# A change to a kernel

A Trainium2 kernel in raw Bass. Each change is traced through the code before it is run; then its result is given, and at the end why.

## The inputs

From the reference program:

~~~python
kernel_name = 'mk_prb_d1_jaxref_r4_85c1eb'
~~~

The reference program's inputs, by name, type and shape:

~~~text
L0_attn_x: float32 [4, 512, 512]
L0_attn_w_in: float32 [512, 2320]
L0_attn_conv_w: float32 [1280, 4]
L0_attn_conv_b: float32 [1280]
L0_attn_dt_bias: float32 [16]
L0_attn_A_log: float32 [16]
L0_attn_D: float32 [16]
L0_attn_norm_w: float32 [1024]
L0_attn_w_out: float32 [1024, 512]
L0_ffn_W1: float32 [2048, 512]
L0_ffn_W2: float32 [512, 2048]
L0_ffn_W3: float32 [2048, 512]
~~~

## The kernel

This version passes the check below. Parts that the changes do not touch are left out, as marked.

~~~python
import numpy as np
import concourse.bass as bass
from concourse import mybir
from contextlib import ExitStack
FP32, FP16, BF16, I32 = mybir.dt.float32, mybir.dt.float16, mybir.dt.bfloat16, mybir.dt.int32
ALU, ACT, AX = mybir.AluOpType, mybir.ActivationFunctionType, mybir.AxisListType
P = 128
NB, L, D = 4, 512, 512
KD = D // P
E, NH, HD, NS = 1024, 16, 64, 128
QE = E // P
CONV = E + 2 * NS
MC, MZ = CONV // P, E // P
TAPS = 4
NC = L // P
HF = 2048
JF = HF // P
EPS = 1e-5
HID = 2.0 ** -24
XS = 1024.0
NT = MC + MZ + 2 * JF
PARTS, W2R = 5, 4
AHEAD = 3
FREE_BANK = 3
DT = 2 * E + 2 * NS
B_TILE, C_TILE = QE, QE + 1
CONV_ORDER = [B_TILE, C_TILE] + list(range(QE))
G0 = 4
N_FRONT = MC + MZ
G1_PIECES = ((4, 8), (8, 12), (12, 16), (16, 18))
RING = (("1", 0), ("3", 0), ("1", 1), ("3", 1), ("1", 2), ("3", 2), ("1", 3), ("3", 3))
NRING = 5
RING_AT = {key: n for n, key in enumerate(RING)}
KC = 4
RAWS = 6
RAW_LEAD = 8
FIRST = ("B G1S C C0 DT C1 Z0 SUM C2 KA0 Z1 C3 K0 KA1 Z2 WOL C4 K1 KA2 Z3 C5 K2 KA3 Z4 C6 K3 KS Z5 C7 Z6 E0 Z7 F0 F1 "
         "A0").split()
FRONT = "CZCCZCZCZCZCPCZCZCPZ"
FIRST_AT = ([("WOQ", q, q // 2 + 1) for q in range(8)] + [("WOS", 0, 6)] + [("WOH", q, q // 2 + 7) for q in range(8)] +
            [("XL", 0, 14), ("HL", 0, 28), ("W2S", 0, 29)] +
            [("F", m, 4 * (m // 2) - 2 + m % 2) for m in range(2, JF)] + [("H", j, 30 + j) for j in range(JF)])
STEP_AT = {
    "T": (3, 7, 17, 26),
    "X": (3, 11, 18, 29),
    "S": (6, 12, 20, 27),
    "R": (8, 16, 24, 35),
    "E": (None, 6, 14, 22),
    "Y": (6, 14, 22, 32),
    "N": (8, 16, 24, 34),
    "Q": (8, 16, 24, 34),
    "V": (10, 18, 26, 36),
    "W": (12, 20, 28, 38),
}
PREP_AT = {"LN": 35, "XT": 40, "DT": 41, "SUM": 48}
def first_front():
    tokens = []
    for t in FIRST:
        head = t if t in ("G1S", "KS") or not t[-1].isdigit() else t[:-1]
        i = 0 if head == t else int(t[-1])
        tokens.append(("C", B_TILE) if t == "B" else ("C", C_TILE) if t == "C" else (head, i))
    return tokens
def make_schedule(b):
    tiles = [(k, j) for j in range(JF) for k in "AU"] + [("G", j) for j in range(JF)]
# ... lines 65 to 85 left out
    for at, _, item in sorted(steps):
        seq += tiles[n:at]
        n = max(n, at)
        seq.append(item)
    return seq + tiles[n:] + [("OUT", 0)]
WEIGHTS, EVICTED = ("C", "Z", "A", "U"), ("C", "Z", "A", "U", "H")
SCHEDULES = [make_schedule(b) for b in range(NB)]
STREAMS = [[key for key in s if key[0] in WEIGHTS] for s in SCHEDULES]
POS = [{key: n for n, key in enumerate(s)} for s in STREAMS]
LAST = SCHEDULES[NB - 1]
assert all(s == STREAMS[1] for s in STREAMS[1:])
def make_evictions():
    order = [(b, key) for b, s in enumerate(SCHEDULES) for key in s if key[0] in EVICTED]
    return {k: n for n, k in enumerate(order)}
EVICTION = make_evictions()
def make_banks(b):
    users = [key for key in SCHEDULES[b] if key[0] in WEIGHTS + ("F",)]
    return {key: ((4 + n, None) if n < 2 else ((n - 2) % 3, users[n - 3] if n >= 5 else None))
            for n, key in enumerate(users)}
BANKS = [make_banks(b) for b in range(NB)]
def make_tanhs(b):
    stream, keys = STREAMS[b], []
    for n, key in enumerate(stream):
        keys += [key] * (key[0] in "ZA") + [stream[n - 1]] * (n > 0 and stream[n - 1][0] == "C")
    return keys
TANH_KEYS = [make_tanhs(b) for b in range(NB)]
TANH = [{key: n for n, key in enumerate(keys)} for keys in TANH_KEYS]
NTANH = len(TANH[0])
C_ORDER = {i: n for n, i in enumerate(CONV_ORDER)}
class Signal:
    def __init__(self, sem, per_batch, start):
        self.sem, self.per_batch, self.start = sem, per_batch, start
    def at(self, nb, i):
        assert nb * self.per_batch + self.start + i >= 0
        return nb * self.per_batch + (self.start + i + 1)
class Steps:
    def __init__(self, sem):
        self.sem, self.n = sem, 0
    def step(self, ins):
        ins.then_inc(self.sem, 1)
        self.n += 1
        return self.n
def build(nc, x, w_in, w_dt, w1, w3, w2, w_out, conv_w, conv_b, dt_bias, a_log, d_cols, norm_w, consts, out):
    w2_mid = nc.dram_tensor("w2_mid", (P, JF, D), FP32, kind="Internal").ap()
    w2_parts = nc.dram_tensor("w2_parts", (JF, P, 2 * D), FP16, kind="Internal").ap()
    w_parts = nc.dram_tensor("w_parts", (NT, P, 2 * KD * P), FP16, kind="Internal").ap()
    cs_rows = nc.dram_tensor("cs_rows", (NB, NC, NH, P), FP32, kind="Internal").ap()
    ecs_rows = nc.dram_tensor("ecs_rows", (NB, NC, NH, P), FP32, kind="Internal").ap()
    ctx = ExitStack()
    with ctx:
        def sb(name, shape, dt=FP32):
            return ctx.enter_context(nc.sbuf_tensor(name, shape, dt))
        def sem(name):
            return ctx.enter_context(nc.semaphore(name))
        con = sb("con", [P, 4 * P])
        ident, tri_le, tri_gt, ones = (con[:, i * P:(i + 1) * P] for i in range(4))
# ... lines 142 to 155 left out
        pool_mark, first = sb("pool_mark", [P, 1]), sb("first", [P, 1])
# ... lines 157 to 160 left out
        used = [0]
        def view(words, dt=FP32):
            a = arena[:, used[0]:used[0] + words]
            used[0] += words
            return a if dt == FP32 else a.bitcast(dt)
        def cut(v, n):
            return v.rearrange("p (a b) -> p a b", a=n)
        def at(start, words):
            return arena[:, start:start + words]
        hid_at = used[0]
        hid_hi, hid_lo = cut(view(JF * L // 2, FP16), JF), cut(view(JF * L // 2, FP16), JF)
        XT = cut(view(MC * L), MC)
        gz = cut(view(MZ * L), MZ)
        csbc_at = used[0]
        csbc, Eb = cut(view(NH * P), NH), cut(view(NH * P), NH)
        Xdt_at = used[0]
        Xdt, Xdec, ecsb, state, t1, XD, y = (view(E) for _ in range(7))
        Bs, Gm = view(P), view(P)
        sqr, small = view(P), view(8)
        ssum, ytot, yhalf, yscl, yinv, nv, nr, ntmp = (small[:, i:i + 1] for i in range(8))
        row = view(1)
        w2_junk = view(D // 2, BF16)
        yh = cut(view(E // 2, FP16), QE)
        yl_at = used[0]
        yl = cut(view(E // 2, FP16), QE)
        raw_at = used[0]
        raw = [cut(view(KD * P), KD) for _ in range(2)]
        parts = [view(KD * P, FP16) for _ in range(PARTS)]
        part_hi = [cut(v[:, 0:KD * P], KD) for v in parts]
        part_lo = [cut(v[:, KD * P:2 * KD * P], KD) for v in parts]
        tb = [view(L) for _ in range(2)]
        acc_at = used[0]
        acc = [view(L) for _ in range(2)]
        hs_at = used[0]
        hs = [view(L) for _ in range(2)]
        w2s_at = used[0]
        w2s = [cut(view(D, FP16), 2) for _ in range(W2R)]
        xraw_at = used[0]
        xraw = cut(view(NC * D), NC)
        racc_at = used[0]
        racc = cut(view(NC * D), NC)
        xr_at = used[0]
        xr = [view(D) for _ in range(2)]
        W4 = NC * NH
        dr, de, du, dl, dm, dtv, av, cs_s, dec, tot = (view(W4) for _ in range(10))
        csT, ecsT = view(L)[0:NH, :], view(L)[0:NH, :]
        st = cut(view(NC * 6), NC)
        mv = cut(view(NC * 2), NC)
        lv, lr, lt, lm = (view(NC) for _ in range(4))
        rstd, nmr, rp1, nmr_cur, rp1_cur = (view(NC) for _ in range(5))
        assert used[0] <= arena_words
        TILE = KD * P
        CHUNK = 4 * TILE
        staged = at(hid_at, 2 * G0 * TILE + 8 * TILE).rearrange("p (n c) -> p n c", c=TILE)
        ring = [at(csbc_at, CHUNK), at(csbc_at + CHUNK, CHUNK)] + [at(Xdt_at + k * CHUNK, CHUNK) for k in range(3)]
        spare_at = Xdt_at + 3 * CHUNK
        ones16 = at(spare_at, P // 2).bitcast(BF16)
        wdt_raw = cut(at(spare_at + P // 2, KD * NH), KD)
        assert P // 2 + KD * NH <= E
        sq_act = at(xr_at, CHUNK // 2).bitcast(BF16)
        sq_pool = at(hs_at, CHUNK // 2).bitcast(BF16)
# ... lines 222 to 227 left out
        def front_raw(p):
            return raw[p] if p < 2 else staged[:, p - 2, :].rearrange("p (k m) -> p k m", k=KD)
        def raw_tile(p):
            return front_raw(p) if p < N_FRONT else raws[(p - N_FRONT) % RAWS]
        ps = ctx.enter_context(nc.psum_tensor("ps", [P, 8 * L], FP32))
        def bank(i, n=1):
            return ps[:, i * L:(i + n) * L]
# ... lines 235 to 247 left out
        d_xraw, d_cst, d_csbc, d_ecsb, d_out = sem("d_xraw"), sem("d_cst"), sem("d_csbc"), sem("d_ecsb"), sem("d_out")
# ... lines 249 to 260 left out
        def signal(name, per_batch, start=0):
            signals.append(Signal(sem(name), per_batch, start))
            return signals[-1]
# ... lines 264 to 273 left out
        ffn_evac = signal("ffn_evac", NC, NC)
        pe_x = signal("pe_x", NC)
        pe_b = signal("pe_b", NC)
        pe_g = signal("pe_g", NC)
        pe_off = signal("pe_off", NC - 1)
        pe_state = signal("pe_state", NC - 1)
        pe_diag = signal("pe_diag", NC, 1)
        pe_tot = signal("pe_tot", NC)
        pe_mean = signal("pe_mean", NC)
        pe_wout = signal("pe_wout", NC, 1)
        gm_ok = signal("gm_ok", NC)
        xdt_ok = signal("xdt_ok", NC)
        bs_ok = signal("bs_ok", NC)
        xd_ok = signal("xd_ok", NC)
        xdec_ok = signal("xdec_ok", NC - 1)
        esub_ok = signal("esub_ok", NC, 1)
        emin_ok = signal("emin_ok", NC)
        eexp_ok = signal("eexp_ok", NC)
        m_ok = signal("m_ok", NC)
        t1_ok = signal("t1_ok", NC - 1, 1)
        t2_ok = signal("t2_ok", NC - 1)
        state0_ok = signal("state0_ok", 1)
        sdec_ok = signal("sdec_ok", NC - 2)
        state_ok = signal("state_ok", NC - 2)
        diag_read = signal("diag_read", NC, 1)
        ygate_ok = signal("ygate_ok", NC)
        sq_ok = signal("sq_ok", NC)
        sqr_ok = signal("sqr_ok", NC)
        mean_read = signal("mean_read", NC)
        yscl_ok = signal("yscl_ok", NC)
        yh_ok = signal("yh_ok", NC)
        yl_ok = signal("yl_ok", NC)
        mamba_evac = signal("mamba_evac", NC, 1)
# ... lines 307 to 318 left out
        pe_cst = signal("pe_cst", 1)
        sums_ok = signal("sums_ok", 1)
        cst_ok = signal("cst_ok", 1)
        ecst_ok = signal("ecst_ok", 1)
        dve_steps, act_steps = sem("dve_steps"), sem("act_steps")
        N_PAR = 6
        def evicted(b, key):
            return evac.at(0, EVICTION[b, key])
        def weight_tile(key):
            kind, i = key
            return w1[i] if kind == "A" else w3[i]
        def group(p):
            return IN0 if p < G0 else IN1 if p < N_FRONT else W13
        def tile_bank(b, key):
            return bank(BANKS[b][key][0])
        def out_bank(c):
            return (bank(FREE_BANK), bank(FREE_BANK)) if c < NC - 1 else (bank(5), bank(5))
        block = ctx.enter_context(nc.Block())
        def load_raw(sp, p):
            q = p - N_FRONT
            if q >= RAWS:
                sp.wait_ge(w_lo.sem, w_lo.at(0, p - RAWS))
            elif q < 2:
                sp.wait_ge(w_lo.sem, w_lo.at(0, q))
            sp.dma_start(raws[q % RAWS].rearrange("p k m -> p (k m)"), weight_tile(STREAMS[0][p])).then_inc(d_raw[q % RAWS], 16)
        def load_w2_raw(sp, k):
            sp.wait_ge(w_lo.sem, w_lo.at(0, G0 - 2 + JF // 2 + k))
            for m in (2 * k, 2 * k + 1):
                sp.dma_start(w2_raw[m], w2[m]).then_inc(d_w2r[k], 16)
        def load_h(sp, j):
            if j >= W2R:
                sp.wait_ge(h_done, j - W2R + 1)
            sp.dma_start(h_raw[j % W2R], w2_mid[:, j, :]).then_inc(d_h[j % W2R], 16)
        def store_parts(sp, p):
            sp.wait_ge(w_lo.sem, w_lo.at(0, p))
            sp.dma_start(w_parts[POS[1][STREAMS[0][p]]], parts[p % PARTS]).then_inc(d_wst[p % PARTS], 16)
        def load_parts(sp, g):
            sp.wait_ge(tile_done.sem, tile_done.at(0, g - PARTS))
            if g < NT + PARTS:
                first = POS[0][STREAMS[1][g - NT]]
                sp.wait_ge(d_wst[g % PARTS], (NT // PARTS) * 16)
                sp.wait_ge(d_wst[first % PARTS], (first // PARTS + 1) * 16)
            sp.dma_start(parts[g % PARTS], w_parts[g % NT]).then_inc(d_parts[g % PARTS], 16)
        def load_w2(sp, b, j):
            sp.wait_ge(w2_used.sem, w2_used.at(b, j - W2R))
            sp.dma_start(w2s[j % W2R], w2_parts[j].rearrange("p (a d) -> p a d", a=2)).then_inc(d_w2s[j % W2R], 16)
        def load_ring(sp, n):
            what, k = RING[n]
            if n >= NRING:
                before, kb = RING[n - NRING]
                if before == "1":
                    sp.wait_ge(k_act, kb + 1)
                else:
                    sp.wait_ge(k_pool, 4 * (kb + 1))
            src = {"1": w1, "3": w3}[what]
            sp.dma_start(ring[n % NRING].rearrange("p (n c) -> p n c", n=4),
                         src[4 * k:4 * k + 4].rearrange("n p c -> p n c")).then_inc(d_ring[n % NRING], 16)
        @block.sync
        def _(sp):
# ... lines 378 to 392 left out
            for b in range(NB):
                for kind, i in SCHEDULES[b]:
# ... lines 395 to 397 left out
                            store_parts(sp, p + 1)
                        if b == 0 and 0 <= p + 1 - (G0 - 2 + JF // 2) < JF // 2:
                            load_w2_raw(sp, p + 1 - (G0 - 2 + JF // 2))
                        if b == 0 and N_FRONT <= p + RAW_LEAD < NT:
                            load_raw(sp, p + RAW_LEAD)
                        g = b * NT + p + PARTS - 1
                        if NT <= g < NB * NT:
                            load_parts(sp, g)
                    if kind == "K":
                        for n in range(NRING + 2 * i, min(NRING + 2 * i + 2, len(RING))):
                            load_ring(sp, n)
                    elif kind == "F":
                        sp.wait_ge(f_out_ok, i + 1)
                        sp.dma_start(w2_mid[i * 8:(i + 1) * 8].rearrange("a j d -> (a j) d"), w2m[i % 2]).then_inc(d_mid[i % 2], 16)
                    elif kind == "HL":
                        sp.wait_ge(esub_ok.sem, esub_ok.at(0, NC - 1))
                        for s in range(2):
                            sp.wait_ge(d_mid[s], 16 * (JF // 2))
                        for j in range(W2R):
                            load_h(sp, j)
                    elif kind == "H":
                        if i + W2R < JF:
                            load_h(sp, i + W2R)
                        sp.wait_ge(evac.sem, evicted(0, (kind, i)))
                        sp.dma_start(w2_parts[i].rearrange("p (a d) -> p a d", a=2), w2s[i % W2R]).then_inc(d_w2st[i % W2R], 16)
                    elif kind == "WOL":
                        sp.wait_ge(pe_xt.sem, pe_xt.at(0, NC - 1))
                        sp.dma_start(wo_raw, w_out.rearrange("(q p) d -> p q d", p=P)).then_inc(d_wo, 16)
                    elif kind == "XL":
                        if b == 0:
                            sp.wait_ge(wo_l, QE)
# ... lines 429 to 442 left out
        def three(out_ap, lhs, rhs, n):
            for i in range(n):
                for s, (a, c) in enumerate(((0, 0), (0, 1), (1, 0))):
                    ins = nc.tensor.matmul(out_ap, lhs(i, a), rhs(i, c), start=(i == 0 and s == 0),
                                           stop=(i == n - 1 and s == 2))
            return ins
        def xt_bank(nb, t):
            return bank(6 + t % 2) if nb else bank(4 + t)
        def pe_transposes(pe, nb, quarters=range(NC)):
            for t in quarters:
                pe.wait_ge(xn_ok.sem, xn_ok.at(nb, t))
                if t >= 2 and nb > 0:
                    pe.wait_ge(xl_ok.sem, xl_ok.at(nb, t - 2))
                for k in range(KD):
                    ins = nc.tensor.transpose(xt_bank(nb, t)[:, k * P:(k + 1) * P], xraw[:, t, k * P:(k + 1) * P], ident)
                ins.then_inc(pe_xt.sem, 1)
        def pe_dt_proj(pe, nb):
            if nb == 0:
                pe.wait_ge(wdt_l, 1)
            pe.wait_ge(xl_ok.sem, xl_ok.at(nb, NC - 1))
            xs, ws = (xh, xl), (wdt_hi, wdt_lo)
            for t in range(NC):
                ins = three(bank(6)[:, t * NH:(t + 1) * NH], lambda k, a: xs[a][:, k, t * P:(t + 1) * P],
                            lambda k, c: ws[c][:, k, :], KD)
            ins.then_inc(pe_dt.sem, 1)
        def pe_cumsums(pe, nb):
            pe.wait_ge(dt_a.sem, dt_a.at(nb, 0))
            nc.tensor.matmul(bank(7)[:, 0:W4], tri_le, av, start=True, stop=True)
            nc.tensor.matmul(bank(7)[:, W4:2 * W4], tri_gt, av, start=True, stop=True)
            nc.tensor.matmul(bank(7)[:, 2 * W4:3 * W4], ones, av, start=True, stop=True).then_inc(pe_sums.sem, 1)
            for t in range(NC):
                ins = nc.tensor.matmul(bank(6)[0:NH, t * P:(t + 1) * P], av[:, t * NH:(t + 1) * NH], tri_le,
                                       start=True, stop=True)
            ins.then_inc(pe_cst.sem, 1)
        def pe_norm(pe, lo, hi, done):
            nc.tensor.matmul(bank(FREE_BANK)[:, 0:hi - lo], ones, row_sq[:, lo:hi], start=True, stop=True).then_inc(done, 1)
        @block.tensor
        def _(pe):
# ... lines 481 to 487 left out
            for b in range(NB):
# ... lines 489 to 502 left out
                def project(key):
                    p = POS[b][key]
                    if b == 0:
                        pe.wait_ge(w_lo.sem, w_lo.at(0, p))
                        if p == 0:
                            pe.wait_ge(xl_ok.sem, xl_ok.at(0, NC - 1))
                    else:
                        pe.wait_ge(d_parts[p % PARTS], ((b - 1) * (NT // PARTS) + p // PARTS + 1) * 16)
                    to = claim(key)
                    w = (part_hi[p % PARTS], part_lo[p % PARTS])
                    three(to, lambda k, a: w[a][:, k, :], lambda k, c: xs[c][:, k, :], KD).then_inc(tile_done.sem, 1)
                for kind, i in SCHEDULES[b]:
# ... lines 515 to 522 left out
                    elif kind == "K":
# ... lines 524 to 533 left out
                        for k in range(KD):
                            ins = nc.tensor.matmul(bank(FREE_BANK), ones16,
                                                   sq_pool.rearrange("p (n k m) -> p n k m", n=4, k=KD)[:, :, k, :],
                                                   start=False, stop=(k == KD - 1))
                        ins.then_inc(k_sums, 1)
                    elif kind == "F":
                        to = claim((kind, i))
# ... lines 541 to 559 left out
                    elif kind == "T":
# ... lines 561 to 570 left out
                        for q in range(QE):
                            ins = nc.tensor.transpose(bank(4, 2)[:, q * P:(q + 1) * P], XT[:, q, cols], ident)
                        ins.then_inc(pe_x.sem, 1)
                        nc.tensor.transpose(bank(6)[:, 0:P], XT[:, B_TILE, cols], ident).then_inc(pe_b.sem, 1)
                        nc.tensor.matmul(bank(7)[:, 0:P], XT[:, B_TILE, cols], XT[:, C_TILE, cols],
                                         start=True, stop=True).then_inc(pe_g.sem, 1)
                    elif kind == "S":
                        pe.wait_ge(bs_ok.sem, bs_ok.at(b, c))
                        pe.wait_ge(gm_ok.sem, gm_ok.at(b, c))
                        if c > 0:
# ... lines 581 to 584 left out
                            for q in range(QE):
                                ins = nc.tensor.matmul(bank(6, 2)[:, q * P:(q + 1) * P], state[:, q * P:(q + 1) * P],
                                                       XT[:, C_TILE, cols], start=True, stop=True)
                            ins.then_inc(pe_off.sem, 1)
                        if c < NC - 1:
                            pe.wait_ge(xdec_ok.sem, xdec_ok.at(b, c))
                            for h in range(2):
                                ins = nc.tensor.matmul(bank(4 + h), Bs, Xdec[:, h * L:(h + 1) * L], start=True, stop=True)
                            ins.then_inc(pe_state.sem, 1)
                    elif kind == "Y":
                        pe.wait_ge(m_ok.sem, m_ok.at(b, c))
                        if c > 0:
                            pe.wait_ge(t1_ok.sem, t1_ok.at(b, c - 1))
                        for h in range(NH):
                            r, q = HD * (h % 2), h // 2
                            ins = nc.tensor.matmul(bank(6, 2)[r:r + HD, q * P:(q + 1) * P], Xdt[:, h * HD:(h + 1) * HD],
                                                   Eb[:, h, :], start=True, stop=True)
                        ins.then_inc(pe_diag.sem, 1)
                    elif kind == "N":
                        pe.wait_ge(sq_ok.sem, sq_ok.at(b, c))
# ... lines 605 to 608 left out
                        else:
                            pe.wait_ge(mamba_evac.sem, mamba_evac.at(b, c - 1))
                        nc.tensor.matmul(out_bank(c)[0][:, 0:1], ones, ssum, start=True, stop=True).then_inc(pe_tot.sem, 1)
                    elif kind == "V":
                        pe.wait_ge(sqr_ok.sem, sqr_ok.at(b, c))
# ... lines 614 to 621 left out
                    elif kind == "G":
# ... lines 623 to 628 left out
                        for t in (0, FREE_BANK, 1, 2):
# ... lines 630 to 633 left out
                            for s, (a, d) in enumerate(((0, 0), (0, 1), (1, 0))):
                                ins = nc.tensor.matmul(bank(t), hw[a][:, i, t * P:(t + 1) * P], w2s[i % W2R][:, d, :],
                                                       start=(i == 0 and s == 0), stop=(i == JF - 1 and s == 2),
                                                       skip_group_check=True)
                        ins.then_inc(w2_used.sem, 1)
                    elif kind == "XT":
                        pe.wait_ge(diag_read.sem, diag_read.at(b, NC - 1))
# ... lines 641 to 645 left out
        def act_xn(act, nb):
            act.wait_ge(ln_ok.sem, ln_ok.at(nb, 0))
            for t in range(NC):
                nc.scalar.activation(xraw[:, t, :], xraw[:, t, :], ACT.Identity, bias=nmr[:, t:t + 1],
                                     scale=rstd[:, t:t + 1]).then_inc(xn_ok.sem, 1)
        def act_xh(act, nb):
            for t in range(NC):
                act.wait_ge(pe_xt.sem, pe_xt.at(nb, t))
                nc.scalar.activation(xh[:, :, t * P:(t + 1) * P], xt_bank(nb, t).rearrange("p (k n) -> p k n", k=KD),
                                     ACT.Copy, scale=XS).then_inc(xh_ok.sem, 1)
        def act_dt(act, steps, nb):
            act.wait_ge(dt_raw.sem, dt_raw.at(nb, 0))
            k = steps.step(nc.scalar.activation(de, dr, ACT.Abs))
            act.wait_ge(steps.sem, k)
            nc.scalar.activation(de, de, ACT.Exp, scale=-1.0).then_inc(dt_exp.sem, 1)
            act.wait_ge(dt_u.sem, dt_u.at(nb, 0))
            nc.scalar.activation(dl, du, ACT.Ln).then_inc(dt_ln.sem, 1)
        def act_sums(act, steps, nb):
            act.wait_ge(pe_sums.sem, pe_sums.at(nb, 0))
            nc.scalar.activation(cs_s, bank(7)[:, 0:W4], ACT.Copy)
            nc.scalar.activation(dec, bank(7)[:, W4:2 * W4], ACT.Exp)
            nc.scalar.activation(tot, bank(7)[:, 2 * W4:3 * W4], ACT.Exp).then_inc(sums_ok.sem, 1)
            act.wait_ge(pe_cst.sem, pe_cst.at(nb, 0))
            if nb > 0:
                act.wait_ge(d_cst, nb * 32)
            nc.scalar.activation(csT, bank(6)[0:NH, :], ACT.Copy).then_inc(cst_ok.sem, 1)
            nc.scalar.activation(ecsT, bank(6)[0:NH, :], ACT.Exp).then_inc(ecst_ok.sem, 1)
            act.wait_ge(cst_ok.sem, cst_ok.at(nb, 0))
            act.dma_start(cs_rows[nb].rearrange("c h l -> h c l"), csT.rearrange("h (c l) -> h c l", c=NC)).then_inc(d_cst, 16)
            act.wait_ge(ecst_ok.sem, ecst_ok.at(nb, 0))
            act.dma_start(ecs_rows[nb].rearrange("c h l -> h c l"), ecsT.rearrange("h (c l) -> h c l", c=NC)).then_inc(d_cst, 16)
        @block.scalar
        def _(act):
            steps = Steps(act_steps)
            act.dma_start(con[:], consts[:, 0:4 * P]).then_inc(d_con, 16)
# ... lines 681 to 683 left out
            def square(junk, w, column, done):
                nc.scalar.activation(junk, w, ACT.Square, accum_out=row_sq[:, column:column + 1]).then_inc(done, 1)
# ... lines 686 to 691 left out
            act.wait_ge(sq_g0, 2)
            square(sq_act[:, 0:KD * NH], wdt_raw.rearrange("p k h -> p (k h)"), SQ_G0 + 2, sq_g0)
            act_xh(act, 0)
            def split_hi(p):
                if p < N_FRONT:
                    act.wait_ge(scale_g0 if p < G0 else scale_g1, 1)
                else:
                    act.wait_ge(d_raw[(p - N_FRONT) % RAWS], ((p - N_FRONT) // RAWS + 1) * 16)
                    act.wait_ge(scale_13, 1)
                act.wait_ge(tile_done.sem, tile_done.at(0, p - PARTS))
                if p >= PARTS:
                    act.wait_ge(d_wst[p % PARTS], (p // PARTS) * 16)
                n = group(p)
                nc.scalar.activation(part_hi[p % PARTS], raw_tile(p), ACT.Copy, scale=scl[:, n:n + 1]).then_inc(w_hi.sem, 1)
            for p in range(AHEAD):
                split_hi(p)
            nc.scalar.activation(wdt_hi[:], wdt_raw, ACT.Copy, scale=scl[:, IN0:IN0 + 1]).then_inc(wdt_h, 1)
            act.wait_ge(d_par, 16 * N_PAR)
            nc.scalar.activation(nega[:], nega[:], ACT.Exp).then_inc(alog_e, 1)
            for k in range(2):
                act.wait_ge(d_g1[k], 16)
                act.wait_ge(sq_g0 if k == 0 else sq_g1, 3 if k == 0 else k)
                square(sq_act, staged[:, G1_PIECES[k][0] - 2:G1_PIECES[k][1] - 2, :].rearrange("p n c -> p (n c)"), SQ_G1 + k, sq_g1)
            for b in range(NB):
                def tanh_slot(key):
                    n = TANH[b][key]
                    if n < 2:
                        if b > 0:
                            act.wait_ge(evac.sem, evicted(b - 1, STREAMS[b - 1][NT - 1]))
                        return tb[n % 2]
                    kind, i = TANH_KEYS[b][n - 2]
                    if kind == "C":
                        act.wait_ge(xt_done.sem, xt_done.at(b, C_ORDER[i]))
                    else:
                        act.wait_ge(evac.sem, evicted(b, (kind, i)))
                    return tb[n % 2]
                def finish(key):
# ... lines 729 to 731 left out
                    if kind == "C":
                        n = C_ORDER[i]
                        act.wait_ge(tile_done.sem, tile_done.at(b, p))
                        act.wait_ge(xt_done.sem, xt_done.at(b, max(n - 2, -1)))
                        if b == 1 and n < 2:
                            act.wait_ge(d_mid[n], 16 * (JF // 2))
                        nc.scalar.activation(acc[n % 2], src, ACT.Identity, scale=cw[:, i, TAPS - 1:TAPS],
                                             bias=cb[:, i:i + 1]).then_inc(acc_ok.sem, 1)
                    elif kind in "ZA":
                        slot = tanh_slot(key)
                        act.wait_ge(tile_done.sem, tile_done.at(b, p))
                        nc.scalar.activation(slot, src, ACT.Tanh, scale=(f_half if kind == "Z" else f_13)[:, 0:1]).then_inc(tanh_ok.sem, 1)
                    else:
                        if i == 0:
                            act.wait_ge(w2_used.sem, w2_used.at(b, -1))
                        act.wait_ge(evac.sem, evicted(b, key))
                        nc.scalar.activation(hid_hi[:, i, :], hs[i % 2], ACT.Copy).then_inc(hid_h.sem, 1)
                    if p > 0 and STREAMS[b][p - 1][0] == "C":
                        last = STREAMS[b][p - 1]
# ... lines 751 to 753 left out
                for kind, i in SCHEDULES[b]:
# ... lines 755 to 774 left out
                    elif kind == "F":
# ... lines 776 to 782 left out
                        elif i >= 2:
                            act.wait_ge(d_mid[i % 2], 16 * (i // 2))
                        nc.scalar.activation(w2m[i % 2], tile_bank(0, (kind, i)), ACT.Copy).then_inc(f_out_ok, 1)
                    elif kind == "H":
                        act.wait_ge(h_done, i + 1)
# ... lines 788 to 790 left out
                        else:
                            act.wait_ge(w2_used.sem, w2_used.at(0, i - W2R))
                            act.wait_ge(d_w2st[i % W2R], 16 * (i // W2R))
                        nc.scalar.activation(w2s[i % W2R][:, 0, :], bank(4), ACT.Copy, scale=f_had[:, 0:1]).then_inc(had_hi, 1)
                    elif kind == "WOQ":
                        act.wait_ge(d_wo, 16)
                        if i > 0:
                            act.wait_ge(sq_wo, i)
                        nc.scalar.activation(wo_junk, wo_raw[:, i, :], ACT.Square, scale=nw[:, i:i + 1],
                                             accum_out=row_sq[:, SQ_WO + i:SQ_WO + i + 1]).then_inc(sq_wo, 1)
                    elif kind == "WOH":
                        act.wait_ge(scale_wo, 1)
                        nc.scalar.activation(wo_hi[:, i, :], wo_raw[:, i, :], ACT.Copy, scale=nws[:, i:i + 1]).then_inc(wo_h, 1)
                    elif kind == "E":
                        if b == 0 and c == 0:
                            act.wait_ge(k_pool, 4 * KC)
                            act.wait_ge(k_act, KC)
                        elif b == 1 and c == 0:
                            act.wait_ge(h_done, JF)
                        act.wait_ge(d_cst, (b + 1) * 32)
                        act.wait_ge(esub_ok.sem, esub_ok.at(b, c - 1))
                        act.dma_start(csbc.rearrange("p h l -> p (h l)"),
                                      cs_rows[b, c].rearrange("h l -> (h l)").partition_broadcast(P)).then_inc(d_csbc, 16)
                        if c > 0:
                            act.wait_ge(t1_ok.sem, t1_ok.at(b, c - 2))
                            for r in range(2):
                                act.dma_start(ecsb[HD * r:HD * r + HD, :].rearrange("p (q l) -> p q l", q=QE),
                                              ecs_rows[b, c].rearrange("(q r) l -> r q l", r=2)[r].partition_broadcast(HD)).then_inc(d_ecsb, 16)
                    elif kind == "T":
                        if b == 0 and c == 0:
                            act.wait_ge(k_sums, KC)
                        act.wait_ge(mamba_evac.sem, mamba_evac.at(b, max(c - 2, -1)))
                        act.dma_start(xr[c % 2], x[b, c * P:(c + 1) * P, :]).then_inc(d_xr[c % 2], 16)
                        act.wait_ge(pe_b.sem, pe_b.at(b, c))
                        nc.scalar.activation(Bs, bank(6)[:, 0:P], ACT.Copy).then_inc(bs_ok.sem, 1)
                        act.wait_ge(diag_read.sem, diag_read.at(b, c - 1))
                        for q in range(QE):
                            ins = nc.scalar.activation(XD[:, q * P:(q + 1) * P], XT[:, q, c * P:(c + 1) * P], ACT.Copy,
                                                       scale=dcol[:, q:q + 1])
                        ins.then_inc(xd_ok.sem, 1)
                    elif kind == "X":
                        act.wait_ge(emin_ok.sem, emin_ok.at(b, c))
                        nc.scalar.activation(Eb, Eb, ACT.Exp).then_inc(eexp_ok.sem, 1)
                    elif kind == "S":
                        if c == 0:
                            act.wait_ge(pe_state.sem, pe_state.at(b, 0))
                            nc.scalar.activation(state, bank(4, 2), ACT.Copy).then_inc(state0_ok.sem, 1)
                    elif kind == "Y":
                        act.wait_ge(ygate_ok.sem, ygate_ok.at(b, c))
                        nc.scalar.activation(t1, y, ACT.Square, accum_out=ssum).then_inc(sq_ok.sem, 1)
                    elif kind == "N":
                        act.wait_ge(yscl_ok.sem, yscl_ok.at(b, c))
                        act.wait_ge(pe_wout.sem, pe_wout.at(b, c - 1))
                        nc.scalar.activation(yh, y.rearrange("p (q l) -> p q l", q=QE), ACT.Copy, scale=yscl).then_inc(yh_ok.sem, 1)
                    elif kind == "LN":
                        act_xn(act, i)
                    elif kind == "XT":
                        act_xh(act, i)
# ... lines 849 to 883 left out
        def dve_xl(dve, nb, quarters=range(NC)):
            for t in quarters:
                dve.wait_ge(xh_ok.sem, xh_ok.at(nb, t))
                nc.vector.scalar_tensor_tensor(out=xl[:, :, t * P:(t + 1) * P], in0=xt_bank(nb, t).rearrange("p (k n) -> p k n", k=KD),
                                               scalar=XS, in1=xh[:, :, t * P:(t + 1) * P], op0=ALU.mult,
                                               op1=ALU.subtract).then_inc(xl_ok.sem, 1)
        def heads(v):
            return v.rearrange("p (c h) -> p c h", c=NC)
        def dve_dt(dve, steps, nb):
# ... lines 893 to 896 left out
            dve.wait_ge(dt_exp.sem, dt_exp.at(nb, 0))
            nc.vector.tensor_scalar(du, de, 1.0, None, ALU.add).then_inc(dt_u.sem, 1)
            dve.wait_ge(dt_u.sem, dt_u.at(nb, 0))
            k = steps.step(nc.vector.scalar_tensor_tensor(out=de, in0=du, scalar=-1.0, in1=de, op0=ALU.add, op1=ALU.subtract))
# ... lines 901 to 911 left out
        def _(dve):
            steps = Steps(dve_steps)
            nc.vector.memset(row_sq[:], 2.0 ** -60).then_inc(guards, 1)
            def to_scale(n, sums, op):
                v, h = total[:, n:n + 1], half[:, n:n + 1]
                k = steps.step(nc.vector.tensor_reduce(out=v, in_=sums, axis=AX.X, op=op))
                dve.wait_ge(steps.sem, k)
                k = steps.step(nc.vector.tensor_scalar(h.bitcast(I32), v.bitcast(I32), 1, 0x3F800000, ALU.logical_shift_right,
                                                       ALU.bitwise_and))
                dve.wait_ge(steps.sem, k)
                steps.step(nc.vector.tensor_scalar(scl[:, n:n + 1].bitcast(I32), h.bitcast(I32), -1, 204 << 23, ALU.mult, ALU.add))
                k = steps.step(nc.vector.tensor_scalar(inv[:, n:n + 1].bitcast(I32), h.bitcast(I32), 1, 50 << 23, ALU.mult, ALU.add))
                dve.wait_ge(steps.sem, k)
# ... lines 925 to 943 left out
            def split_lo(p):
                dve.wait_ge(w_hi.sem, w_hi.at(0, p))
                n = group(p)
                nc.vector.scalar_tensor_tensor(out=part_lo[p % PARTS], in0=raw_tile(p), scalar=scl[:, n:n + 1],
                                               in1=part_hi[p % PARTS], op0=ALU.mult, op1=ALU.subtract).then_inc(w_lo.sem, 1)
            for p in range(AHEAD):
                split_lo(p)
            dve.wait_ge(wdt_h, 1)
            nc.vector.scalar_tensor_tensor(out=wdt_lo[:], in0=wdt_raw, scalar=scl[:, IN0:IN0 + 1], in1=wdt_hi[:],
                                           op0=ALU.mult, op1=ALU.subtract).then_inc(wdt_l, 1)
            dve.wait_ge(d_con, 16)
            steps.step(nc.vector.tensor_scalar(cmean[:], ones[:, 0:1], 1.0 / E, None, ALU.mult))
            nc.vector.tensor_copy(ones16, ones).then_inc(ones16_ok, 1)
            dve.wait_ge(alog_e, 1)
            steps.step(nc.vector.tensor_scalar(nega[:], nega[:], -1.0, None, ALU.mult))
            for b in range(NB):
                def silu_conv(key):
                    n = TANH[b][key]
                    dve.wait_ge(tanh_ok.sem, tanh_ok.at(b, n))
                    nc.vector.scalar_tensor_tensor(out=XT[:, key[1], :], in0=tb[n % 2], scalar=1.0,
                                                   in1=acc[C_ORDER[key[1]] % 2], op0=ALU.add,
                                                   op1=ALU.mult).then_inc(xt_done.sem, 1)
                def finish(key):
# ... lines 967 to 970 left out
                    if kind == "C":
# ... lines 972 to 978 left out
                        for s in range(1, TAPS):
# ... lines 980 to 982 left out
                            if s < TAPS - 1:
# ... lines 984 to 986 left out
                                dve.wait_ge(steps.sem, k)
                        ins.then_inc(evac.sem, 1)
                    elif kind == "Z":
                        dve.wait_ge(tanh_ok.sem, tanh_ok.at(b, tanh[key]))
                        nc.vector.scalar_tensor_tensor(out=gz[:, i, :], in0=tb[tanh[key] % 2], scalar=1.0, in1=src,
                                                       op0=ALU.add, op1=ALU.mult).then_inc(evac.sem, 1)
                    elif kind == "A":
                        dve.wait_ge(tanh_ok.sem, tanh_ok.at(b, tanh[key]))
                        dve.wait_ge(hid_l.sem, hid_l.at(b, max(i - 2, -1)))
                        nc.vector.scalar_tensor_tensor(out=hs[i % 2], in0=tb[tanh[key] % 2], scalar=1.0, in1=src,
                                                       op0=ALU.add, op1=ALU.mult).then_inc(evac.sem, 1)
# ... lines 998 to 1004 left out
                for kind, i in SCHEDULES[b]:
# ... lines 1006 to 1021 left out
                    elif kind == "K":
                        dve.wait_ge(k_sums, i + 1)
                        nc.vector.tensor_reduce(out=row_sq[:, SQ_13 + i:SQ_13 + i + 1], in_=bank(FREE_BANK), axis=AX.X,
                                                op=ALU.max).then_inc(k_read, 1)
                    elif kind == "KS":
                        dve.wait_ge(k_read, KC)
                        to_scale(W13, row_sq[:, SQ_13:SQ_13 + KC + 1], ALU.max)
                        k = steps.step(nc.vector.tensor_scalar(f_13[:], inv[:, W13:W13 + 1], 0.5 / XS, None, ALU.mult))
                        dve.wait_ge(steps.sem, k)
# ... lines 1031 to 1040 left out
                    elif kind == "H":
                        dve.wait_ge(had_hi, i + 1)
                        nc.vector.scalar_tensor_tensor(out=w2s[i % W2R][:, 1, :], in0=bank(4), scalar=f_had[:, 0:1],
                                                       in1=w2s[i % W2R][:, 0, :], op0=ALU.mult, op1=ALU.subtract).then_inc(evac.sem, 1)
                    elif kind == "WOS":
                        dve.wait_ge(sum_wo, 1)
# ... lines 1047 to 1049 left out
                    elif kind == "WOH":
                        dve.wait_ge(wo_h, i + 1)
                        nc.vector.scalar_tensor_tensor(out=wo_lo[:, i, :], in0=wo_raw[:, i, :], scalar=nws[:, i:i + 1],
                                                       in1=wo_hi[:, i, :], op0=ALU.mult, op1=ALU.subtract).then_inc(wo_l, 1)
                    elif kind == "T":
                        dve.wait_ge(pe_x.sem, pe_x.at(b, c))
                        nc.vector.tensor_tensor(Xdt.rearrange("p (h d) -> p h d", h=NH),
                                                bank(4, 2).rearrange("p (h d) -> p h d", h=NH),
                                                dtv[:, c * NH:(c + 1) * NH].unsqueeze(2).to_broadcast([P, NH, HD]),
                                                ALU.mult).then_inc(xdt_ok.sem, 1)
                        dve.wait_ge(pe_g.sem, pe_g.at(b, c))
                        nc.vector.tensor_tensor(Gm, bank(7)[:, 0:P], tri_le, ALU.mult).then_inc(gm_ok.sem, 1)
                    elif kind == "X":
                        dve.wait_ge(eexp_ok.sem, eexp_ok.at(b, c))
                        dve.wait_ge(gm_ok.sem, gm_ok.at(b, c))
                        nc.vector.tensor_tensor(Eb, Eb, Gm.unsqueeze(1).to_broadcast([P, NH, P]), ALU.mult).then_inc(m_ok.sem, 1)
                    elif kind == "S":
                        if c > 0:
                            dve.wait_ge(pe_off.sem, pe_off.at(b, c - 1))
                            dve.wait_ge(d_ecsb, (b * (NC - 1) + c) * 32)
                            nc.vector.tensor_tensor(t1, bank(6, 2), ecsb, ALU.mult).then_inc(t1_ok.sem, 1)
                    elif kind == "R":
                        if 0 < c < NC - 1:
                            dve.wait_ge(pe_state.sem, pe_state.at(b, c))
                            dve.wait_ge(sdec_ok.sem, sdec_ok.at(b, c - 1))
                            nc.vector.tensor_tensor(state, bank(4, 2), state, ALU.add).then_inc(state_ok.sem, 1)
                    elif kind == "Y":
                        dve.wait_ge(pe_diag.sem, pe_diag.at(b, c))
                        if c > 0:
                            dve.wait_ge(t2_ok.sem, t2_ok.at(b, c - 1))
                        else:
# ... lines 1081 to 1100 left out
                    elif kind == "V":
                        y3 = y.rearrange("p (q l) -> p q l", q=QE)
                        dve.wait_ge(yh_ok.sem, yh_ok.at(b, c))
                        nc.vector.scalar_tensor_tensor(out=yl, in0=y3, scalar=yscl, in1=yh, op0=ALU.mult,
                                                       op1=ALU.subtract).then_inc(yl_ok.sem, 1)
                        dve.wait_ge(pe_mean.sem, pe_mean.at(b, c))
                        nc.vector.tensor_scalar(nv, out_bank(c)[0][:, 1:2], EPS, None, ALU.add).then_inc(mean_read.sem, 1)
# ... lines 1108 to 1127 left out
                    elif kind == "OUT":
                        dve.wait_ge(w2_used.sem, w2_used.at(b, JF - 1))
                        dve.wait_ge(mamba_evac.sem, mamba_evac.at(b, NC - 1))
                        for t in range(NC):
                            nc.vector.scalar_tensor_tensor(out=racc[:, t, :], in0=bank(t), scalar=f_w2[:, 0:1],
                                                           in1=racc[:, t, :], op0=ALU.mult, op1=ALU.add).then_inc(ffn_evac.sem, 1)
        @block.gpsimd
        def _(pool):
            for b in range(NB):
                for kind, i in SCHEDULES[b]:
                    c = i
                    if kind == "U":
                        pool.wait_ge(hid_h.sem, hid_h.at(b, i))
                        nc.gpsimd.tensor_tensor(hid_lo[:, i, :], hs[i % 2], hid_hi[:, i, :], ALU.subtract).then_inc(hid_l.sem, 1)
                    elif kind == "KA":
                        n = RING_AT["3", i]
                        pool.wait_ge(d_ring[n % NRING], 16 * (n // NRING + 1))
                        if i > 0:
                            pool.wait_ge(k_sums, i)
                        for s in range(4):
                            piece = slice(s * TILE, (s + 1) * TILE)
                            nc.gpsimd.tensor_tensor(sq_pool[:, piece], ring[n % NRING][:, piece], ring[n % NRING][:, piece],
                                                    ALU.mult).then_inc(k_pool, 1)
                    elif kind == "E":
                        pool.wait_ge(d_csbc, (b * NC + (c + 1)) * 16)
                        pool.wait_ge(sums_ok.sem, sums_ok.at(b, 0))
                        pool.wait_ge(pe_diag.sem, pe_diag.at(b, c - 1))
                        nc.gpsimd.tensor_tensor(Eb, csbc, cs_s[:, c * NH:(c + 1) * NH].unsqueeze(2).to_broadcast([P, NH, P]),
                                                ALU.subtract).then_inc(esub_ok.sem, 1)
                        pool.wait_ge(esub_ok.sem, esub_ok.at(b, c))
                        nc.gpsimd.tensor_tensor(pool_mark[:], ones[:, 0:1], ones[:, 0:1], ALU.mult)
                        nc.gpsimd.tensor_scalar(Eb, Eb, 0.0, -3.0e38, ALU.min, ALU.max).then_inc(emin_ok.sem, 1)
                    elif kind == "T":
                        if c < NC - 1:
                            pool.wait_ge(xdt_ok.sem, xdt_ok.at(b, c))
                            nc.gpsimd.tensor_tensor(Xdec.rearrange("p (h d) -> p h d", h=NH), Xdt.rearrange("p (h d) -> p h d", h=NH),
                                                    dec[:, c * NH:(c + 1) * NH].unsqueeze(2).to_broadcast([P, NH, HD]),
                                                    ALU.mult).then_inc(xdec_ok.sem, 1)
                    elif kind == "S" and c > 0:
                        pool.wait_ge(t1_ok.sem, t1_ok.at(b, c - 1))
                        pool.wait_ge(xd_ok.sem, xd_ok.at(b, c))
                        nc.gpsimd.tensor_tensor(XD, XD, t1, ALU.add).then_inc(t2_ok.sem, 1)
                        if c < NC - 1:
                            nc.gpsimd.tensor_tensor(state.rearrange("p (h d) -> p h d", h=NH), state.rearrange("p (h d) -> p h d", h=NH),
                                                    tot[:, c * NH:(c + 1) * NH].unsqueeze(2).to_broadcast([P, NH, HD]),
                                                    ALU.mult).then_inc(sdec_ok.sem, 1)
def constants():
    k = np.arange(P)
    signs = 1.0 - 2.0 * (np.array([[bin(a & c).count("1") for c in k] for a in k]) % 2)
    sixteen = np.kron(signs[:16, :16], np.eye(8))
    return np.concatenate([np.eye(P), k[:, None] <= k[None, :], k[:, None] > k[None, :],
                           np.ones((P, P)), signs, sixteen], axis=1).astype(np.float32)
def kernel(L0_attn_x, L0_attn_w_in, L0_attn_conv_w, L0_attn_conv_b, L0_attn_dt_bias, L0_attn_A_log, L0_attn_D,
           L0_attn_norm_w, L0_attn_w_out, L0_ffn_W1, L0_ffn_W2, L0_ffn_W3):
# ... lines 1182 to 1185 left out
    def tiled(w, columns):
        return np.stack([w[:, col:col + P].reshape(KD, P, P).transpose(1, 0, 2).reshape(P, KD * P) for col in columns])
# ... lines 1188 to 1190 left out
    def shuffled(w):
        return w.reshape(JF, 8, 16, D).transpose(0, 2, 1, 3).reshape(HF, D).T
    arrays = {
        "x": con(L0_attn_x),
        "w_in": con(tiled(w_in, in_columns)),
        "w_dt": con(w_in[:, DT:DT + NH].reshape(KD, P, NH).transpose(1, 0, 2).reshape(P, KD * NH)),
        "w1": con(tiled(shuffled(np.asarray(L0_ffn_W1)), blocks)),
        "w3": con(tiled(shuffled(np.asarray(L0_ffn_W3)), blocks)),
# ... lines 1199 to 1209 left out
    args = [nc.dram_tensor(n, a.shape, mybir.dt.from_np(a.dtype), kind="ExternalInput").ap() for n, a in arrays.items()]
    out = nc.dram_tensor("out", (NB, L, D), FP32, kind="ExternalOutput").ap()
# ... lines 1212 to 1215 left out
~~~

## The check

Each version is built for the chip and then run in the instruction-level simulator with its race detector on. The run must end, and the outputs must be finite and agree with the reference within bounds. A version can fail by a data race, a semaphore race, a deadlock, NaN or inf, wrong values, a read of memory that it has not written, or a refusal by the build. The simulator fills memory that was never written with NaN and refuses most reads of bytes that still belong to an earlier tile.

## Change 1, to the kernel above

~~~diff
--- before.py
+++ after.py
@@ -46,6 +46,7 @@
     "S": (6, 12, 20, 27),
     "R": (8, 16, 24, 35),
     "E": (None, 6, 14, 22),
+    "D": (2, 9, 16, 24),
     "Y": (6, 14, 22, 32),
     "N": (8, 16, 24, 34),
     "Q": (8, 16, 24, 34),
@@ -286,8 +287,7 @@
         bs_ok = signal("bs_ok", NC)
         xd_ok = signal("xd_ok", NC)
         xdec_ok = signal("xdec_ok", NC - 1)
-        esub_ok = signal("esub_ok", NC, 1)
-        emin_ok = signal("emin_ok", NC)
+        erelu_ok = signal("erelu_ok", NC, 1)
         eexp_ok = signal("eexp_ok", NC)
         m_ok = signal("m_ok", NC)
         t1_ok = signal("t1_ok", NC - 1, 1)
@@ -410,7 +410,7 @@
                         sp.wait_ge(f_out_ok, i + 1)
                         sp.dma_start(w2_mid[i * 8:(i + 1) * 8].rearrange("a j d -> (a j) d"), w2m[i % 2]).then_inc(d_mid[i % 2], 16)
                     elif kind == "HL":
-                        sp.wait_ge(esub_ok.sem, esub_ok.at(0, NC - 1))
+                        sp.wait_ge(erelu_ok.sem, erelu_ok.at(0, NC - 1))
                         for s in range(2):
                             sp.wait_ge(d_mid[s], 16 * (JF // 2))
                         for j in range(W2R):
@@ -808,7 +808,7 @@
                         elif b == 1 and c == 0:
                             act.wait_ge(h_done, JF)
                         act.wait_ge(d_cst, (b + 1) * 32)
-                        act.wait_ge(esub_ok.sem, esub_ok.at(b, c - 1))
+                        act.wait_ge(erelu_ok.sem, erelu_ok.at(b, c - 1))
                         act.dma_start(csbc.rearrange("p h l -> p (h l)"),
                                       cs_rows[b, c].rearrange("h l -> (h l)").partition_broadcast(P)).then_inc(d_csbc, 16)
                         if c > 0:
@@ -828,9 +828,16 @@
                             ins = nc.scalar.activation(XD[:, q * P:(q + 1) * P], XT[:, q, c * P:(c + 1) * P], ACT.Copy,
                                                        scale=dcol[:, q:q + 1])
                         ins.then_inc(xd_ok.sem, 1)
-                    elif kind == "X":
-                        act.wait_ge(emin_ok.sem, emin_ok.at(b, c))
-                        nc.scalar.activation(Eb, Eb, ACT.Exp).then_inc(eexp_ok.sem, 1)
+                    elif kind == "D":
+                        act.wait_ge(d_csbc, (b * NC + (c + 1)) * 16)
+                        act.wait_ge(sums_ok.sem, sums_ok.at(b, 0))
+                        act.wait_ge(pe_diag.sem, pe_diag.at(b, c - 1))
+                        for h in range(NH):
+                            ins = nc.scalar.activation(Eb[:, h, :], csbc[:, h, :], ACT.Relu, bias=cs_s[:, c * NH + h:c * NH + h + 1],
+                                                       scale=-1.0)
+                        ins.then_inc(erelu_ok.sem, 1)
+                        act.wait_ge(erelu_ok.sem, erelu_ok.at(b, c))
+                        nc.scalar.activation(Eb, Eb, ACT.Exp, scale=-1.0).then_inc(eexp_ok.sem, 1)
                     elif kind == "S":
                         if c == 0:
                             act.wait_ge(pe_state.sem, pe_state.at(b, 0))
@@ -1148,15 +1155,6 @@
                             piece = slice(s * TILE, (s + 1) * TILE)
                             nc.gpsimd.tensor_tensor(sq_pool[:, piece], ring[n % NRING][:, piece], ring[n % NRING][:, piece],
                                                     ALU.mult).then_inc(k_pool, 1)
-                    elif kind == "E":
-                        pool.wait_ge(d_csbc, (b * NC + (c + 1)) * 16)
-                        pool.wait_ge(sums_ok.sem, sums_ok.at(b, 0))
-                        pool.wait_ge(pe_diag.sem, pe_diag.at(b, c - 1))
-                        nc.gpsimd.tensor_tensor(Eb, csbc, cs_s[:, c * NH:(c + 1) * NH].unsqueeze(2).to_broadcast([P, NH, P]),
-                                                ALU.subtract).then_inc(esub_ok.sem, 1)
-                        pool.wait_ge(esub_ok.sem, esub_ok.at(b, c))
-                        nc.gpsimd.tensor_tensor(pool_mark[:], ones[:, 0:1], ones[:, 0:1], ALU.mult)
-                        nc.gpsimd.tensor_scalar(Eb, Eb, 0.0, -3.0e38, ALU.min, ALU.max).then_inc(emin_ok.sem, 1)
                     elif kind == "T":
                         if c < NC - 1:
                             pool.wait_ge(xdt_ok.sem, xdt_ok.at(b, c))
~~~

### Trace

1. Hunks in order.
- `STEP_AT` gains `"D": (2, 9, 16, 24)`, a new schedule item for c = 0..3.
- `esub_ok` (NC, start 1) and `emin_ok` go. `erelu_ok` (NC, start 1) arrives.
- SP's `HL` wait and ACT's `E` wait move from `esub_ok` to `erelu_ok`.
- ACT's `X` branch is replaced by `D`: 16 Relu activations from csbc into Eb with bias from cs_s, then an in-place Exp on Eb.
- Pool's `E` branch goes, with its waits on d_csbc, sums_ok and pe_diag and its write of pool_mark.

2. Is the arithmetic kept? The old value is exp(max(min(csbc - cs_s, 0), -3e38)). The new one is `ACT.Relu, bias=cs_s[:, c * NH + h:...], scale=-1.0`, which gives relu(cs_s - csbc), and then Exp with scale -1.0, which gives exp(-relu(cs_s - csbc)) = exp(min(csbc - cs_s, 0)). For c = 2, h = 5 the bias column is 37, the column that the old broadcast over `cs_s[:, c*NH:(c+1)*NH]` used for head 5. The largest column is 63 and W4 is 64. Without the clamp a very negative difference still gives 0. Values agree.

3. Are the operands legal? ScalarE computes func(scale * in + bias) with a per-partition pointer operand, as the Trainium skill's "ScalarE: Activation LUTs" states, and the same page puts relu in every table set. Input, output and bias are FP32 in SBUF. `Eb[:, h, :]` and `csbc[:, h, :]` are [P, 128] slices. Nothing to refuse here.

4. Reading csbc: E of chunk c issues the DMA with `.then_inc(d_csbc, 16)`, and D waits (b*4 + c + 1)*16. At b=0, c=0 that is 16; at b=1, c=2 it is 112; at b=3, c=3 it is 256, after 16 loads. Each next load waits for erelu_ok of c-1, so only one csbc load is in flight and the count is unambiguous.

5. Overwriting csbc: E1 waits `erelu_ok.at(0, 0)` = 2, that is the start value 1 plus D0. E0 of batch 1 waits at(1, -1) = 5, that is 1 plus four. Only the last Relu increments. ACT is a strict FIFO (the skill's PSUM page), and completion of the sixteenth stands for the earlier ones just as in the XD loop with `ins.then_inc(xd_ok.sem, 1)`. `HL` waits at(0, 3) = 5, after the final csbc read of batch 0. The lines that preload the start values are left out; erelu_ok is declared with the same start as esub_ok.

6. Does Exp read Eb too soon? `act.wait_ge(erelu_ok.sem, erelu_ok.at(b, c))` sits between the last Relu and Exp, so the same-engine read after write has a semaphore. DVE's X then waits eexp_ok(c) and multiplies into Eb, and m_ok releases PE's Y. D of c+1 waits `pe_diag.at(b, c - 1)` with its own c: 2 for D1 in batch 0, 5 for D0 in batch 1. PE's reads of Eb are therefore over before the next Relu.

7. Batch 0 overlays: csbc is ring[0] and Eb is ring[1], 2048 words each. Before its first csbc load ACT waits `k_pool, 4 * KC` and `k_act, KC` in E0. D0 further waits for that load, so the ring readers are done before Eb is written.

8. Deadlock: ACT now waits pe_diag directly. D1 (9) needs Y0 on PE (6), D2 (16) needs Y1 (14), D3 (24) needs Y2 (22). ACT's own Y item at 6, 14 and 22 already waits ygate_ok(c), whose DVE producer waits pe_diag(c). So D adds no later dependency there. In the forward direction D is at 2, 9, 16, 24 and DVE's X at 3, 11, 18, 29, so D issues first. E1..E3 at 6, 14, 22 precede D1..D3 and follow D0..D2. D0 in batch 0 follows E0 in FIRST. make_schedule is partly left out, so the insertion of STEP_AT kinds and the place of E0 in later batches are not visible.

9. The removed Pool wait on sums_ok also covered Pool's reads of `dec` (T) and `tot` (S). Is dec now read unordered? Pool T waits xdt_ok(c), made by DVE. Before T, DVE evicted that batch's Z tiles after `tanh_ok`. Those tanhs follow act_sums on the ACT queue: in FIRST, SUM precedes Z1..Z7, and for later batches SUM is at 48 of the previous batch. FIFO completion on ACT, then tanh_ok, then DVE program order, then xdt_ok, orders dec before Pool. S waits t1_ok, a still later DVE result, so tot is covered.

10. The opposite direction: ACT used to learn through emin_ok(3) that Pool had passed S2. Can act_sums of the next batch now overwrite dec or tot under a Pool read? The last tot read is Pool S2, incrementing sdec_ok. DVE's R2 (24) waits `sdec_ok.at(b, 1)`; DVE's Y3 (32) follows, and ACT's Y3 waits its ygate_ok, before SUM at 48. The last dec read is Pool T2; PE's S2 waits xdec_ok(2) and increments pe_state, which DVE's R2 also waits on. Both writes come after. cs_s is now read and written by ACT alone: D waits on sums_ok before its Relus read it, and on erelu_ok after the last Relu, ahead of the next batch's write.

11. Other Pool neighbours. Xdec written at T1 against PE S0's reads: pe_x(1) is incremented after S0 in PE order, and xdt_ok(1) follows pe_x(1). State scaled at S1: t1_ok(0) follows pe_off(0), whose matmuls read state. PE's wait for state before them lies in lines 581-584, left out; Pool's removed E branch never waited on state0_ok or state_ok, so it supplied no direct order there. XD still has xd_ok. pool_mark is left unwritten, and no printed line reads it.

12. Weighing: no printed line leaves a fault. The riskiest access is Pool's read of `dec` without sums_ok, closed by `dve.wait_ge(tanh_ok.sem, ...)` ahead of the xdt_ok producer, together with ACT order. The remaining doubt is the hidden scheduling code and any hidden use of the removed signals. The forecast is a pass.

Verdict before the run: it passes the check (chance of passing: 88 in 100).

### Result

The version passed the check. It also gave the right result on a Trainium2 chip.

## Why change 1 passed

A near version produced NaN or inf:

~~~text
NonfiniteError: dt.float32@arena_set+17536:[[45925, 128], [1, 128]]_acted has 4211 nonfinite elements, 25.701904296875%
~~~

From that version to this one (the hunks that bear on the fault; 4 others are left out):

~~~diff
--- before.py
+++ after.py
@@ -662,5 +663,5 @@
         def act_sums(act, steps, nb):
             act.wait_ge(pe_sums.sem, pe_sums.at(nb, 0))
-            nc.scalar.activation(ncs, bank(7)[:, 0:W4], ACT.Copy, scale=-1.0)
+            nc.scalar.activation(cs_s, bank(7)[:, 0:W4], ACT.Copy)
             nc.scalar.activation(dec, bank(7)[:, W4:2 * W4], ACT.Exp)
             nc.scalar.activation(tot, bank(7)[:, 2 * W4:3 * W4], ACT.Exp).then_inc(sums_ok.sem, 1)
@@ -833,6 +834,9 @@
                         act.wait_ge(pe_diag.sem, pe_diag.at(b, c - 1))
                         for h in range(NH):
-                            ins = nc.scalar.activation(Eb[:, h, :], csbc[:, h, :], ACT.Exp, bias=ncs[:, c * NH + h:c * NH + h + 1])
-                        ins.then_inc(eexp_ok.sem, 1)
+                            ins = nc.scalar.activation(Eb[:, h, :], csbc[:, h, :], ACT.Relu, bias=cs_s[:, c * NH + h:c * NH + h + 1],
+                                                       scale=-1.0)
+                        ins.then_inc(erelu_ok.sem, 1)
+                        act.wait_ge(erelu_ok.sem, erelu_ok.at(b, c))
+                        nc.scalar.activation(Eb, Eb, ACT.Exp, scale=-1.0).then_inc(eexp_ok.sem, 1)
                     elif kind == "S":
                         if c == 0:
@@ -1066,6 +1070,5 @@
                         dve.wait_ge(eexp_ok.sem, eexp_ok.at(b, c))
                         dve.wait_ge(gm_ok.sem, gm_ok.at(b, c))
-                        nc.vector.scalar_tensor_tensor(out=Eb, in0=Eb, scalar=1.0, in1=Gm.unsqueeze(1).to_broadcast([P, NH, P]),
-                                                       op0=ALU.min, op1=ALU.mult).then_inc(m_ok.sem, 1)
+                        nc.vector.tensor_tensor(Eb, Eb, Gm.unsqueeze(1).to_broadcast([P, NH, P]), ALU.mult).then_inc(m_ok.sem, 1)
                     elif kind == "S":
                         if c > 0:
~~~

The easiest place to break is the masked half. Where the row index exceeds the column, `csbc - cs_s` is positive and can be large; `Gm`, multiplied by `tri_le`, is zero there, but Exp runs first. The new D takes `ACT.Relu` with `bias=cs_s[...]` and `scale=-1.0`, giving relu(cs_s - csbc), then `nc.scalar.activation(Eb, Eb, ACT.Exp, scale=-1.0)`. The Exp argument is therefore never above zero and its result never above 1. `act.wait_ge(erelu_ok.sem, erelu_ok.at(b, c))` orders the two.

The near version ran `ACT.Exp` straight on csbc with `bias=ncs`, and bounded it only afterwards, by DVE's `op0=ALU.min` with 1.0. Counting the printed views, csbc begins at word 17408, so the message's 17536 with `[1, 128]` is `csbc[:, 1, :]`; `_acted` likely means that operand after the function. 4211 of 16384 values is the printed 25.70%, below the 8128 masked pairs, which fits overflow in that half. The message stops at the activation, ahead of DVE's bound.

The rule comes from code and message: bound the exponent before Exp, since a later minimum or mask leaves the intermediate infinite. Whether the near version's final output on a chip would be right was not run.

The trace in hindsight. The forecast was right. Step 2 decided it: it derived "exp(-relu(cs_s - csbc)) = exp(min(csbc - cs_s, 0))", which keeps every exponent at or below zero, although it stressed the negative side and did not name overflow as the danger. Step 6 closed the Relu-to-Exp read with the erelu_ok wait. Steps 5, 8, 9, 10 and 11 leaned partly on left-out lines: the start values of the signals, `make_schedule`, the increment of `ygate_ok`, ACT's SUM branch, and PE's waits for state. The pass settles those doubts for the simulator, and the chip run gave the right result.

To carry over. When a subtraction, clamp and Exp are fused or moved between engines, check that the clamp still acts on the exponent before Exp, including on entries that a later mask sets to zero.
